# A change to a kernel

A Trainium2 kernel in raw Bass for eight cores. Each change is traced through the code before it is run; then its result is given, and at the end why.

## The inputs

From the reference program:

~~~python
kernel_name = 'mk_seq_postln_d1_jaxref_2048_c16edf'
def setup_inputs(seed: int = 0):
    np.random.seed(seed)
    _w = jnp.asarray
    def _L0_attn_setup():
        import jax, jax.numpy as jnp
        import numpy as np
        N_HEAD = 16
        N_KV_HEAD = 4
        WINDOW = 256
        ROPE_BASE = 10000.0
        def _rotate_half(x):
            h = x.shape[-1] // 2
            return jnp.concatenate([-x[..., h:], x[..., :h]], axis=-1)
        def _rope_cos_sin(T, D):
            inv_freq = 1.0 / ROPE_BASE ** (jnp.arange(0, D, 2, dtype=jnp.float32) / D)
            t = jnp.arange(T, dtype=jnp.float32)
            freqs = t[:, None] * inv_freq[None, :]
            emb = jnp.concatenate([freqs, freqs], axis=-1)
            return (jnp.cos(emb)[None, None], jnp.sin(emb)[None, None])
        def _masks(T, w):
            tq = jnp.arange(T)
            tk = jnp.arange(T)
            causal = tk[None, :] <= tq[:, None]
            i_blk = tq // w * w
            k_start = jnp.maximum(0, i_blk - w // 2)
            upper = tq - (i_blk - k_start)
            local = (tk[None, :] >= k_start[:, None]) & (tk[None, :] <= upper[:, None])
            return (causal, local)
        key = jax.random.key(seed)
        k0, k1, k2, k3, k4 = jax.random.split(key, 5)
        B, T, C = (1, 2048, 2048)
        D = C // N_HEAD
        s = 0.02
        return {'x': jax.random.normal(k0, (B, T, C), dtype=jnp.float32), 'wq': jax.random.normal(k1, (C, N_HEAD * D), dtype=jnp.float32) * s, 'wk': jax.random.normal(k2, (C, N_KV_HEAD * D), dtype=jnp.float32) * s, 'wv': jax.random.normal(k3, (C, N_KV_HEAD * D), dtype=jnp.float32) * s, 'wo': jax.random.normal(k4, (C, C), dtype=jnp.float32) * s}
    _L0_attn_in = _L0_attn_setup()
    def _L0_ffn_setup():
        import jax, jax.numpy as jnp
        import numpy as np
        LN_EPS = 1e-05
        L2_EPS = 1e-12
        def _l2norm(v, axis):
            n = jnp.sqrt(jnp.sum(v * v, axis=axis, keepdims=True))
            return v / jnp.maximum(n, L2_EPS)
        key = jax.random.key(seed)
        ks = jax.random.split(key, 4)
        B, N, D, E, S, H = (8, 2048, 2048, 16, 128, 512)
        x = jax.random.normal(ks[0], (B, N, D), dtype=jnp.float32)
        mu = jax.random.normal(ks[1], (D, E, S), dtype=jnp.float32) / np.sqrt(D)
        W1 = jax.random.normal(ks[2], (E, D, H), dtype=jnp.float32) * np.sqrt(2.0 / D)
        W2 = jax.random.normal(ks[3], (E, H, D), dtype=jnp.float32) * np.sqrt(2.0 / (H + D))
        return {'x': x, 'gamma': jnp.ones((D,), jnp.float32), 'beta': jnp.zeros((D,), jnp.float32), 'mu': mu, 'scale': jnp.ones((1,), jnp.float32), 'W1': W1, 'b1': jnp.zeros((E, H), jnp.float32), 'W2': W2, 'b2': jnp.zeros((E, D), jnp.float32)}
    _L0_ffn_in = _L0_ffn_setup()
    _d = {
        "L0_attn_x": _L0_attn_in["x"],
        "L0_attn_wq": _L0_attn_in["wq"],
        "L0_attn_wk": _L0_attn_in["wk"],
        "L0_attn_wv": _L0_attn_in["wv"],
        "L0_attn_wo": _L0_attn_in["wo"],
        "L0_ffn_gamma": _L0_ffn_in["gamma"],
        "L0_ffn_beta": _L0_ffn_in["beta"],
        "L0_ffn_mu": _L0_ffn_in["mu"],
        "L0_ffn_scale": _L0_ffn_in["scale"],
        "L0_ffn_W1": _L0_ffn_in["W1"],
        "L0_ffn_b1": _L0_ffn_in["b1"],
        "L0_ffn_W2": _L0_ffn_in["W2"],
        "L0_ffn_b2": _L0_ffn_in["b2"],
    }
    _x0 = _d["L0_attn_x"]
    _d["L0_attn_x"] = jax.random.normal(jax.random.fold_in(jax.random.key(seed), 1), (16, 2048, 2048), dtype=_x0.dtype)
    del _x0
    return _d
~~~

## The kernel

This version passes the check below. Parts that the changes do not touch are left out, as marked.

~~~python
import numpy as np
import ml_dtypes
import contextlib
import concourse.bass as bass
import concourse.mybir as mybir
from concourse.bass_utils import run_bass_kernel_spmd
F32 = mybir.dt.float32
BF16 = mybir.dt.bfloat16
F16 = mybir.dt.float16
U8 = mybir.dt.uint8
AF = mybir.ActivationFunctionType
ALU = mybir.AluOpType
AX = mybir.AxisListType
BF = ml_dtypes.bfloat16
T = 2048
C = 2048
NH = 16
NKV = 4
NE = 16
HH = 512
NCH = 16
NELEM = 2
# ... lines 23 to 25 left out
def host_constants():
# ... lines 27 to 36 left out
    return dict(
        cs=np.ascontiguousarray(np.stack([cos.astype(np.float16), sin.astype(np.float16)])),
        tri=np.ascontiguousarray(tri),
        ident=np.eye(128, dtype=BF),
# ... lines 41 to 51 left out
def window_items(i):
    G = i // 2
    outs = [("o", i - 1, nt, dg) for nt in range(2) for dg in range(4)] if i else []
# ... lines 55 to 74 left out
def attention_plan():
# ... lines 76 to 79 left out
    def tick():
# ... lines 81 to 83 left out
        for _, step in due:
# ... lines 85 to 157 left out
    def alone(items):
        for item in items:
            for _ in pieces(item):
# ... lines 161 to 178 left out
    alone([("o", 15, nt, dg) for nt in range(2) for dg in range(4)])
# ... lines 180 to 185 left out
    def new(self, name, n):
        if n <= self.value.get(name, 0):
            return False
        self.value[name] = n
        return True
def build_program():
# ... lines 192 to 194 left out
    IN, MID = "ExternalInput", "Internal"
    d_x = dram("x", [NELEM, T, C], F32, IN)
    d_xT = dram("xT_r", [NELEM * 4, 4, 128, 2048], F32, IN)
    d_qkv = dram("wqkv_r", [NSLAB, 128, 2048], F32, IN)
    d_wo = dram("wo", [C, C], F32, IN)
    d_mu = dram("mu_r", [NE, 128, 2048], F32, IN)
    d_w1 = dram("W1_r", [NE, 4, 128, 2048], F32, IN)
    d_w2 = dram("W2_r", [NE, 4, 128, 2048], F32, IN)
    d_b1 = dram("b1_r", [128, NE * 4], F32, IN)
    d_b2 = dram("b2", [NE, C], F32, IN)
    d_gam = dram("gamma", [1, C], F32, IN)
    d_bet = dram("beta", [1, C], F32, IN)
    d_scale = dram("scale", [1, 1], F32, IN)
    d_cs = dram("cs", [2, 128, T], F16, IN)
    d_tri = dram("tri", [128, 128], BF16, IN)
    d_id = dram("ident", [128, 128], BF16, IN)
    d_out = dram("out", [NELEM, T, C], F32, "ExternalOutput")
    d_x1 = dram("x1sp", [NELEM, T, C], F32, MID)
    d_xln = dram("xlnsp", [NELEM, T, C], BF16, MID)
    d_et = dram("etsp", [NCH, 128, 2048], BF16, MID)
    d_qkvc = dram("wqkv_c", [NSLAB, 128, 2048], BF16, MID)
    d_muc = dram("mu_c", [NE, 128, 2048], BF16, MID)
    d_w1c = dram("w1_c", [NE, 4, 128, 2048], BF16, MID)
    d_w2c = dram("w2_c", [NE, 4, 128, 2048], BF16, MID)
    st = contextlib.ExitStack()
    with st:
# ... lines 221 to 223 left out
        def v(off, dtype, cols):
            esz = {F32: 4, BF16: 2, F16: 2}[dtype]
            assert off % 4 == 0 and off + cols * esz <= TOTAL, (off, cols)
            return AR[:, off:off + cols * esz].bitcast(dtype)
        WO, XT, RING, RP, QB = 0, 65536, 81920, 94208, 102400
        KT, VA, OT, LOC = 120832, 137216, 153856, 170240
        Y, XL, GAM, EB, CONST = 174336, 190720, 194816, 203008, 218880
# ... lines 231 to 253 left out
        ident = v(CONST, BF16, 128)
# ... lines 255 to 262 left out
        rs = v(CONST + 1232, F32, 2)
        nb = v(CONST + 1240, F32, 1)
# ... lines 265 to 277 left out
        RE, RMU, RXL, MISC = 0, 65536, 131072, 196608
        Eg = v(RE, BF16, 32768).rearrange("p (g n c) -> p g n c", g=8, n=16)
        sout = [v(RE + e * 4096, BF16, 2048) for e in range(NE)]
        slab = [v(RMU + i * 4096, BF16, 2048) for i in range(16)]
        mu_pair = [v(RMU + i * 32768, BF16, 16384).rearrange("p (e c s) -> p e c s", e=8, c=16)
                   for i in range(2)]
        siT = [v(RMU + 40960 + i * 8192, BF16, 4096).rearrange("p (c s) -> p c s", c=16)
               for i in range(3)]
        rx = [v(RXL + n * 4096, BF16, 2048) for n in range(NCH)]
        xlnT = [v(212992, BF16, 2048), v(208896, BF16, 2048)]
        etst = v(204800, BF16, 2048)
        hv = [v(MISC + i * 1024, BF16, 512) for i in range(2)]
# ... lines 290 to 296 stand in the diff
        pr16 = [b.bitcast(BF16) for b in pr]
# ... lines 298 to 303 stand in the diff
        slabs = slab_order()
        slab_no = {x: k for k, x in enumerate(slabs)}
# ... lines 306 to 356 left out
        def e_free(i, h):
            H = i * 16 + h
            return 2 * H if h < 2 and i % 4 == 0 else 2 * (H - 1)
        def sl_count(el, j):
            return 16 * (el * (1 + len(range(j, 128, 10)) if j < 10 else el) + 1)
# ... lines 362 to 367 stand in the diff
                 "b_tx", "b_lg", "b_te", "b_dp", "b_ws", "b_th", "b_cb", "b_E", "b_et", "b_si", "b_h", "b_g",
# ... lines 369 to 375 stand in the diff
        S = {n: E(nc.semaphore(n)) for n in names}
        block = E(nc.Block())
        @block.tensor
        def _(e):
# ... lines 380 to 395 left out
            for p in plan:
                if p[0] in "kq":
                    _, G, s, x = p
# ... lines 399 to 402 left out
                    for c in range(4 * x, 4 * x + 4):
                        m = e.matmul(out=pr[b], lhsT=w[:, c * 128:(c + 1) * 128],
                                     rhs=xT[:, c * 512:(c + 1) * 512], start=c == 0, stop=c == NCH - 1)
                    if x == 3:
                        m.then_inc(S["pr"], 1)
                elif p[0] == "v":
                    _, G, kv, a = p
                    b = bank(p[:-1])
                    w = slab_in(G, "v", kv)
                    for c in range(NCH):
                        if c % 4 == 0 and new(f"D_xT{c // 4}", 16 * (G + 1)):
                            e.wait_ge(S[f"D_xT{c // 4}"], 16 * (G + 1))
                        m = e.matmul(out=pr[b][:, a * 128:(a + 1) * 128],
                                     lhsT=xT[:, c * 512 + a * 128:c * 512 + (a + 1) * 128],
                                     rhs=w[:, c * 128:(c + 1) * 128], start=c == 0, stop=c == NCH - 1)
                    if a == 3:
                        m.then_inc(S["pr"], 1)
                elif p[0] == "s":
                    _, i, h, ch = p
# ... lines 422 to 436 left out
                elif p[0] == "pv":
                    _, i, h, q = p
# ... lines 439 to 449 left out
                    for j in range(end + 1):
                        o = j * 256 + (128 if q and j <= 2 * w else 0)
                        m = e.matmul(out=ob[q][:, 0:129], lhsT=eb[:, o:o + 128], rhs=vaug[:, j, kv, 0:129],
                                     start=j == 0, stop=j == end)
                    if w > 0 and q == 0:
                        m = e.matmul(out=ob[q][:, 256:385], lhsT=lc[0], rhs=vaug[:, 2 * w - 1, kv, 0:129],
                                     start=True, stop=True)
                    elif w > 0:
                        o = (2 * w - 1) * 256 + 128
                        e.matmul(out=ob[q][:, 256:385], lhsT=eb[:, o:o + 128], rhs=vaug[:, 2 * w - 1, kv, 0:129],
                                 start=True, stop=False)
                        m = e.matmul(out=ob[q][:, 256:385], lhsT=lc[1], rhs=vaug[:, 2 * w, kv, 0:129],
                                     start=False, stop=True)
                    m.then_inc(S["pv"], 1)
                elif p[0] == "t":
                    _, i, pair = p
                    val = 2 * (i * 16 + pair * 2 + 1) + 2
# ... lines 467 to 469 left out
                    for x in range(4):
                        m = e.transpose(pr16[b][:, x * 128:(x + 1) * 128],
                                        osv[pair % 2][:, x * 128:(x + 1) * 128], ident)
                    m.then_inc(S["pr"], 1)
                elif p[0] == "o":
                    _, i, nt, dg, x = p
# ... lines 476 to 478 left out
                    for h in range(4 * x, 4 * x + 4):
                        if new("oT", i * 8 + h // 2 + 1):
                            e.wait_ge(S["oT"], i * 8 + h // 2 + 1)
                        m = e.matmul(out=pr[b], lhsT=oT[i % 2][:, nt, h, :],
                                     rhs=wo[h][:, dg * 512:(dg + 1) * 512], start=h == 0, stop=h == NH - 1)
                    if x == 3:
                        m.then_inc(S["pr"], 1)
                elif p[0] == "m" and p[2] < 2:
                    _, e_, hf = p
                    n = mu_no["m", e_]
                    b = bank(p[:-1])
                    if new("musq", 2 * n - 1 + hf):
                        e.wait_ge(S["musq"], 2 * n - 1 + hf)
                    for c in range(8):
                        m = e.matmul(out=pr[b][:, 0:128], lhsT=ones, rhs=musq[:, c * 128:(c + 1) * 128],
                                     start=hf == 0 and c == 0, stop=hf == 1 and c == 7)
                    m.then_inc(S["pr" if hf else "mu1"], 1)
            for el in range(NELEM):
                def turn_x(n, hf):
                    if new(f"D_rx{n}", 16 * (2 * el + 1)):
                        e.wait_ge(S[f"D_rx{n}"], 16 * (2 * el + 1))
                    if n > 0:
                        if new("b_xt", el * 32 + (n - 1) * 2 + hf + 1):
                            e.wait_ge(S["b_xt"], el * 32 + (n - 1) * 2 + hf + 1)
# ... lines 503 to 510 stand in the diff
                    m.then_inc(S["b_tx"], 1)
                def logits(n, pair):
# ... lines 513 to 515 left out
                    for j in range(pair * 8, pair * 8 + 8):
                        if new(f"D_sl{j}", sl_count(el, j)):
                            e.wait_ge(S[f"D_sl{j}"], sl_count(el, j))
                    if n > 0:
                        val = el * 32 + (n - 1) * 2 + pair + 1
                        if new("b_E", val):
# ... lines 522 to 527 stand in the diff
                                         lhsT=xlnT[n % 2][:, c * 128:(c + 1) * 128],
                                         rhs=mu_pair[pair][:, s * 4:s * 4 + 4, c, :],
                                         start=c == 0, stop=c == NCH - 1)
                    m.then_inc(S["b_lg"], 1)
                def turn_e(n, hf):
                    val = el * 32 + n * 2 + hf + 1
# ... lines 534 to 537 left out
                            e.wait_ge(S["b_et"], val - 2)
                    elif el == 0:
# ... lines 540 to 545 stand in the diff
                                        Eg[:, s // 2, n, (s % 2) * 128:(s % 2 + 1) * 128], ident)
                    m.then_inc(S["b_te"], 1)
                def disp(gp, cp):
                    b = cp % 2
                    n_ = el * 64 + gp * 8 + cp
                    val = el * 32 + (32 if gp > 3 else 31)
                    if new("b_E", val):
                        e.wait_ge(S["b_E"], val)
                    if gp == 0 and cp < 2:
                        if new("b_xt", el * 32 + 32):
                            e.wait_ge(S["b_xt"], el * 32 + 32)
                    elif new("b_si", n_ - 1):
                        e.wait_ge(S["b_si"], n_ - 1)
                    for s in range(2):
                        c = cp * 2 + s
                        for n in range(NCH):
                            m = e.matmul(out=ob[b][:, s * 256:(s + 1) * 256],
                                         lhsT=rx[n][:, c * 128:(c + 1) * 128], rhs=Eg[:, gp, n, :],
                                         start=n == 0, stop=n == NCH - 1)
                    m.then_inc(S["b_dp"], 1)
                def w1(e_):
# ... lines 567 to 592 stand in the diff
                        e.wait_ge(S["b_g"], el * 16 + e_ + 1)
                    if e_ == 0 and new("b_et", el * 32 + 32):
                        e.wait_ge(S["b_et"], el * 32 + 32)
                    if e_ == 0 and new("b_E", el * 32 + 32):
                        e.wait_ge(S["b_E"], el * 32 + 32)
                    for c in range(4):
                        k = e_ * 8 + 4 + c
                        if new(f"D_sl{k % 10}", w_count(el, k)):
                            e.wait_ge(S[f"D_sl{k % 10}"], w_count(el, k))
                        for dg in range(4):
                            if e_ > 0 and new("b_so", (el * 16 + e_ - 1) * 4 + dg + 1):
                                e.wait_ge(S["b_so"], (el * 16 + e_ - 1) * 4 + dg + 1)
                            m = e.matmul(out=so[dg], lhsT=hT[e_ % 2][:, c * 128:(c + 1) * 128],
                                         rhs=slab[k % 10][:, dg * 512:(dg + 1) * 512], start=c == 0, stop=c == 3)
                        m.then_inc(S["b_ws"], 1)
                turn_x(0, 0)
                turn_x(0, 1)
                for n in range(NCH):
                    if n + 1 < NCH:
                        turn_x(n + 1, 0)
                    logits(n, 0)
                    if n + 1 < NCH:
# ... lines 615 to 619 left out
                        turn_e(n - 1, 1)
                for cp in range(8):
# ... lines 622 to 654 stand in the diff
                        m.then_inc(S["b_cb"], 1)
        @block.scalar
        def _(e):
            new = Passed().new
            e.wait_ge(S["const"], 1)
            for p in plan:
                if p[0] in "kq" and p[-1] == 3:
# ... lines 662 to 667 left out
                    e.activation(out=qraw[(r - 1) % 2], in_=pr[(n - 1) % 2], func=AF.Copy).then_inc(S["qraw"], 1)
                elif p[0] == "v" and p[-1] == 3:
                    _, G, kv, _a = p
# ... lines 671 to 675 left out
                    e.activation(out=vaug[:, g * 4:g * 4 + 4, kv, 0:128],
                                 in_=pr[(n - 1) % 2].rearrange("p (t d) -> p t d", t=4),
                                 func=AF.Copy).then_inc(S["vst"], 1)
                elif p[0] == "s":
                    _, i, h, ch = p
# ... lines 681 to 691 left out
                elif p[0] == "t":
                    _, i, pair = p
# ... lines 694 to 698 left out
                    e.activation(out=oT[i % 2][:, :, pair * 2:pair * 2 + 2, :],
                                 in_=pr16[(n - 1) % 2][:, 0:512].rearrange("p (a h d) -> p a h d", a=2, h=2),
                                 func=AF.Copy).then_inc(S["oT"], 1)
                elif p[0] == "ln2":
                    _, i, nt = p
                    el, n, L = i // 8, (i % 8) * 2 + nt, ln_no[i, nt]
                    e.wait_ge(S["nb"], L)
                    e.activation(out=yv[nt], in_=yv[nt], func=AF.Identity, bias=nb,
                                 scale=rs[:, 0:1]).then_inc(S["yn"], 1)
                    e.wait_ge(S["yn"], L)
                    e.dma_start(out=d_x1[el, n * 128:(n + 1) * 128, :], in_=yv[nt]).then_inc(S[f"D_x1st{nt}"], 16)
# ... lines 710 to 715 left out
            for el in range(NELEM):
                def expo(n, pair):
                    val = el * 32 + n * 2 + pair + 1
# ... lines 719 to 722 left out
                    if el and new("b_cb", el * 64):
                        e.wait_ge(S["b_cb"], el * 64)
                    e.activation(out=Eg[:, pair * 4:pair * 4 + 4, n, :],
                                 in_=sc[pair].rearrange("p (g c) -> p g c", g=4), func=AF.Exp,
                                 bias=negS, scale=rn[el][:, n:n + 1],
                                 accum_out=rsp[:, n, pair:pair + 1]).then_inc(S["b_E"], 1)
                def evict_e(n, hf):
# ... lines 730 to 735 stand in the diff
                        if new("b_cs", el * 32 + n * 2):
                            e.wait_ge(S["b_cs"], el * 32 + n * 2)
                    e.activation(out=etst[:, hf * 1024:(hf + 1) * 1024], in_=pr16[hf],
                                 func=AF.Copy).then_inc(S["b_et"], 1)
                def evict_d(gp, cp):
                    n = el * 64 + gp * 8 + cp + 1
                    if new("b_dp", n):
                        e.wait_ge(S["b_dp"], n)
                    if gp < 3 and new("b_lg", el * 32 + 32):
                        e.wait_ge(S["b_lg"], el * 32 + 32)
                    if gp > 2 and new("b_ws", el * 128 + (2 * (gp - 3) + 1) * 8 + 4):
                        e.wait_ge(S["b_ws"], el * 128 + (2 * (gp - 3) + 1) * 8 + 4)
                    e.activation(out=siT[gp % 3][:, cp * 2:cp * 2 + 2, :],
                                 in_=ob[cp % 2].rearrange("p (c s) -> p c s", c=2),
                                 func=AF.Copy).then_inc(S["b_si"], 1)
                def evict_h(e_):
                    if new("b_ws", el * 128 + e_ * 8 + 4):
                        e.wait_ge(S["b_ws"], el * 128 + e_ * 8 + 4)
                    if new("b_csi", el + 1):
# ... lines 755 to 761 stand in the diff
                        e.wait_ge(S["b_th"], el * 16 + e_ + 1)
                    if e_ >= 2 and new("b_ws", el * 128 + (e_ - 1) * 8):
# ... lines 764 to 782 stand in the diff
                        evict_e(n - 1, 0)
                    expo(n, 1)
                    if n:
                        evict_e(n - 1, 1)
                for cp in range(8):
# ... lines 788 to 808 stand in the diff
            nd = 0
            e.memset(mhalf, -0.5)
# ... lines 811 to 818 left out
            def ln_stats(L, s6):
                nonlocal nd
                if new("yn", L - 1):
                    e.wait_ge(S["yn"], L - 1)
# ... lines 823 to 835 left out
            def ln_bias(L):
                e.wait_ge(S["pow"], L)
                e.tensor_scalar(out=nb, in0=mv[:, 0:1], scalar1=rs[:, 0:1], scalar2=-1.0,
                                op0=ALU.mult, op1=ALU.mult).then_inc(S["nb"], 1)
# ... lines 840 to 856 left out
            for p in plan:
                if p[0] in "kq" and p[-1] == 3:
                    kind, G, s, _ = p
# ... lines 860 to 881 left out
                elif p[0] == "pv":
                    _, i, h, q = p
                    H, w, pair, r = i * 16 + h, i % 8, h // 2, rec[q]
                    blk = osv[pair % 2][:, (q * 2 + h % 2) * 128:(q * 2 + h % 2 + 1) * 128]
                    P = i * 8 + pair
                    e.wait_ge(S["pv"], 2 * H + q + 1)
                    free = pr_no["t", (P - 2) // 8, (P - 2) % 8] if P >= 2 else 0
                    if w == 0:
                        e.reciprocal(out=r[:, 0:1], in_=ob[q][:, 128:129]).then_inc(S["dv"], 1)
# ... lines 891 to 894 left out
                        e.tensor_scalar(out=blk, in0=ob[q][:, 0:128], scalar1=r[:, 0:1], scalar2=2.0,
                                        op0=ALU.mult, op1=ALU.mult).then_inc(S["os"], 1)
                    else:
                        e.reciprocal(out=r, in_=ob[q][:, 128:385:256]).then_inc(S["dv"], 1)
                        nd += 1
                        e.wait_ge(S["dv"], nd)
                        e.tensor_scalar(out=gpv[q], in0=ob[q][:, 0:128], scalar1=r[:, 0:1], scalar2=None,
# ... lines 902 to 906 left out
                        e.scalar_tensor_tensor(out=blk, in0=ob[q][:, 256:384], scalar=r[:, 1:2], in1=gpv[q],
                                               op0=ALU.mult, op1=ALU.add).then_inc(S["os"], 1)
                elif p[0] == "o" and p[-1] == 3:
                    _, i, nt, dg, _x = p
                    n, R = pr_no[p[:-1]], res_no[p[:-1]]
                    y = yv[nt][:, dg * 512:(dg + 1) * 512]
                    if new("pr", n):
                        e.wait_ge(S["pr"], n)
                    if new(f"D_y{nt}", 16 * (i + 1)):
                        e.wait_ge(S[f"D_y{nt}"], 16 * (i + 1))
                    e.tensor_tensor(out=y, in0=pr[(n - 1) % 2], in1=y, op=ALU.add).then_inc(S["res"], 1)
                    e.wait_ge(S["res"], R)
                    e.bn_stats(out=st6[:, dg * 6:(dg + 1) * 6], in_=y).then_inc(S["dv"], 1)
# ... lines 920 to 924 left out
                elif p[0] == "ln3":
                    _, i, nt = p
                    el, n, L = i // 8, (i % 8) * 2 + nt, ln_no[i, nt]
                    e.wait_ge(S["yn"], L)
# ... lines 929 to 932 left out
                    e.scalar_tensor_tensor(out=xlv, in0=yv[nt], scalar=rs[:, 1:2], in1=gamv, op0=ALU.mult,
# ... lines 934 to 943 left out
                elif p[0] == "m":
                    _, e_, hf = p
                    n = mu_no["m", e_]
                    if hf < 2:
                        if new("D_muld", 16 * n):
                            e.wait_ge(S["D_muld"], 16 * n)
                        if hf:
# ... lines 951 to 953 left out
                        x = mus[:, hf * 1024:(hf + 1) * 1024]
# ... lines 955 to 966 left out
                                        op=ALU.mult).then_inc(S["mus"], 1)
                elif p[0] == "end":
# ... lines 969 to 975 stand in the diff
                    if n > 1:
                        if new("b_lg", el * 32 + (n - 2) * 2 + 2):
                            e.wait_ge(S["b_lg"], el * 32 + (n - 2) * 2 + 2)
# ... lines 979 to 988 stand in the diff
                    val = el * 32 + n * 2 + hf + 1
                    if new("b_et", val):
                        e.wait_ge(S["b_et"], val)
# ... lines 992 to 999 stand in the diff
                        copy_x(n + 1, 1)
# ... lines 1001 to 1003 left out
                sum_e(NCH - 1, 0)
                sum_e(NCH - 1, 1)
# ... lines 1006 to 1015 left out
                nd += 1
                e.wait_ge(S["dv"], nd)
                e.reciprocal(out=rsi, in_=rtmp).then_inc(S["b_rsi"], 1)
                for e_ in range(NE):
                    val = el * 128 + e_ * 8 + 8
                    if new("b_ws", val):
                        e.wait_ge(S["b_ws"], val)
                    e.wait_ge(S[f"D_b2{e_ % 2}"], 16 * (el * 8 + e_ // 2 + 1))
                    for dg in range(4):
                        e.tensor_tensor(out=sout[e_][:, dg * 512:(dg + 1) * 512], in0=so[dg],
                                        in1=b2v[e_ % 2][:, dg * 512:(dg + 1) * 512],
                                        op=ALU.add).then_inc(S["b_so"], 1)
                e.wait_ge(S["b_rsi"], el + 1)
                L0 = N_LN + el * 16
                for n in range(NCH):
# ... lines 1031 to 1041 stand in the diff
                        e.bn_stats(out=s6[:, dg * 6:(dg + 1) * 6], in_=y).then_inc(S["dv"], 1)
                        nd += 1
                        if n and dg == 0:
                            ln_stats(L0 + n, (st6, st6b)[(n - 1) % 2])
# ... lines 1046 to 1051 stand in the diff
            new = Passed().new
            e.wait_ge(S["const"], 1)
# ... lines 1054 to 1071 left out
            for p in plan:
# ... lines 1073 to 1085 left out
                elif p[0] == "s" and p[3] == chunks(p[1] % 8) - 1:
                    _, i, h, ch = p
# ... lines 1088 to 1103 left out
                elif p[0] == "ln1":
                    L = ln_no[p[1:]]
                    e.wait_ge(S["stat"], L)
                    e.tensor_tensor(out=rs, in0=pw, in1=mhalf, op=ALU.pow).then_inc(S["pow"], 1)
# ... lines 1108 to 1122 left out
                elif p[0] == "m" and p[2] == 2 and p[1] + 1 < NE and p[1] != 3:
# ... lines 1124 to 1129 left out
            for L in range(N_LN + 1, N_LN + 33):
                e.wait_ge(S["stat"], L)
                e.tensor_tensor(out=rs, in0=pw, in1=mhalf, op=ALU.pow).then_inc(S["pow"], 1)
        @block.sync
        def _(e):
            new = Passed().new
            e.dma_start(out=ident, in_=d_id).then_inc(S["D_const"], 16)
# ... lines 1137 to 1163 left out
            def load_y(i, nt):
                el, n = i // 8, (i % 8) * 2 + nt
                e.dma_start(out=yv[nt], in_=d_x[el, n * 128:(n + 1) * 128, :]).then_inc(S[f"D_y{nt}"], 16)
            def load_mu_slab(el, j):
                e.dma_start(out=slab[j], in_=d_muc[j]).then_inc(S[f"D_sl{j}"], 16)
            def load_xln(el, n):
                e.dma_start(out=rx[n], in_=d_xln[el, n * 128:(n + 1) * 128, :]).then_inc(S[f"D_rx{n}"], 16)
            for p in plan:
# ... lines 1172 to 1181 left out
                elif p[0] == "ln3":
                    _, i, nt = p
                    el, n, L = i // 8, (i % 8) * 2 + nt, ln_no[i, nt]
                    e.wait_ge(S["xg"], L)
                    if i < 15:
                        e.wait_ge(S[f"D_x1st{nt}"], 16 * (i + 1))
# ... lines 1188 to 1193 left out
                elif p[0] == "end":
# ... lines 1195 to 1197 left out
                    for j in range(9):
                        load_mu_slab(0, j)
                    e.wait_ge(S["pv"], 512)
                    for j in range(9, 16):
                        load_mu_slab(0, j)
                    e.wait_ge(S["D_xlst"], 16 * 16)
                    for n in range(5):
                        load_xln(0, n)
# ... lines 1206 to 1209 left out
            for nt in range(2):
                e.wait_ge(S[f"D_x1st{nt}"], 256)
            for n in range(5, NCH):
                load_xln(0, n)
            for el in range(NELEM):
                def store_et(n):
                    e.wait_ge(S["b_et"], el * 32 + n * 2 + 2)
                    e.dma_start(out=d_et[n], in_=etst).then_inc(S["D_etst"], 16)
                for n in range(NCH - 1):
                    store_et(n)
                def load_w(k):
                    e_, s = k // 8, k % 8
                    src = d_w1c[e_, s] if s < 4 else d_w2c[e_, s - 4]
                    if k < 10:
                        if new("b_lg", el * 32 + 32):
                            e.wait_ge(S["b_lg"], el * 32 + 32)
                        if new("D_pre", 512):
                            e.wait_ge(S["D_pre"], 512)
                    elif new("b_ws", el * 128 + k - 9):
                        e.wait_ge(S["b_ws"], el * 128 + k - 9)
                    e.dma_start(out=slab[k % 10], in_=src).then_inc(S[f"D_sl{k % 10}"], 16)
# ... lines 1231 to 1273 stand in the diff
def _stage_weights(inputs):
    def f32(name):
# ... lines 1276 to 1280 left out
    w1 = f32("L0_ffn_W1").reshape(NE, 4, 4, 128, HH).transpose(0, 1, 3, 2, 4)
    w = dict(
        wqkv_r=np.ascontiguousarray(qkv),
        wo=np.ascontiguousarray(f32("L0_attn_wo")),
        mu_r=np.ascontiguousarray(cols(f32("L0_ffn_mu").reshape(C, NE * 128), NE)),
        W1_r=np.ascontiguousarray(w1.reshape(NE, 4, 128, 2048)),
        W2_r=np.ascontiguousarray(f32("L0_ffn_W2").reshape(NE, 4, 128, 2048)),
        b1_r=np.ascontiguousarray(f32("L0_ffn_b1").reshape(NE * 4, 128).T),
# ... lines 1289 to 1291 left out
        scale=np.ascontiguousarray(f32("L0_ffn_scale").reshape(1, 1)),
# ... lines 1293 to 1309 left out
~~~

## The check

Each version is built for the chip and then run in the instruction-level simulator with its race detector on. The run must end, and the outputs must be finite and agree with the reference within bounds. A version can fail by a data race, a semaphore race, a deadlock, NaN or inf, wrong values, a read of memory that it has not written, or a refusal by the build. The simulator fills memory that was never written with NaN and refuses most reads of bytes that still belong to an earlier tile. The race detector takes semaphore waits and drains, with what follows from them, as order. Queue order serves between TensorE's matmuls and transposes, except in the row-tile case below; on another engine it does not order a compute instruction's write after an earlier compute instruction's read, whatever the distance. It also counts as data races, when nothing orders them, two engines on one PSUM bank and 32-partition quadrant, reads included; two matmuls from different row tiles of one tiling mode into one bank and quadrant; and two Pool instructions in which different Q7 cores both read or both write the same 16 partitions, the cores being counted from each operand's start partition. A wait on an engine's compute instruction covers its earlier compute instructions. Most reads of SBUF or PSUM bytes last written under another tensor's name are refused, padding included.

## Change 1, to the kernel above

~~~diff
--- before.py
+++ after.py
@@ -290,7 +290,8 @@
         hT = [v(MISC + 2048 + i * 1024, BF16, 512) for i in range(2)]
         b2v = [v(MISC + 4096 + i * 8192, F32, 2048) for i in range(2)]
         csp = v(217088, F32, 256).rearrange("p (n s) -> p n s", s=16)
-        y2 = [v(MISC + i * 8192, F32, 2048) for i in range(2)]
+        y2 = [v(o, F32, 2048) for o in (RMU + 40960, RMU + 57344, RMU + 49152, RMU + 32768,
+                                        MISC + 8192, MISC)]
         sc = [E(nc.psum_tensor(f"sc{i}", [128, 1024], F32)).ap() for i in range(2)]
         ob = [E(nc.psum_tensor(f"ob{i}", [128, 512], F32)).ap() for i in range(2)]
         pr = [E(nc.psum_tensor(f"pr{i}", [128, 512], F32)).ap() for i in range(2)]
@@ -298,6 +299,8 @@
         ob16 = [b.bitcast(BF16) for b in ob]
         hp = sc[0][:, 0:512]
         hpT = sc[0][:, 512:1024].bitcast(BF16)
+        hp_of = [hp] * 15 + [ob[0]]
+        hpT_of = [hpT] * 15 + [ob16[1]]
         so = [sc[1][:, 0:512], sc[1][:, 512:1024], pr[0], pr[1]]
         grp = [[sc[0][:, 0:512], sc[0][:, 512:1024], ob[0], ob[1]], so]
         plan = attention_plan()
@@ -362,6 +365,10 @@
         def w_count(el, k):
             j = k % 10
             return 16 * (el * (1 + len(range(j, 128, 10))) + 1 + k // 10 + 1)
+        def row_buf(n):
+            return n % 4 if n < 14 else n - 10
+        def row_count(el, n):
+            return 16 * (el * (4, 4, 3, 3, 1, 1)[row_buf(n)] + (n // 4 if n < 14 else 0) + 1)
         names = ["const", "sc", "pv", "pr", "mu1", "exp", "qraw", "vst", "oT", "musqrt", "yn",
                  "rt", "rope", "os", "res", "stat", "nb", "xg", "xl", "mv2", "musq", "mus", "dv",
                  "mask", "pow", "rnp", "rn",
@@ -369,7 +376,8 @@
                  "b_xt", "b_cs", "b_csi", "b_rsi", "b_so", "b_cy",
                  "D_const", "D_gb", "D_wo", "D_cs", "D_xlst", "D_pre", "D_muld", "D_must", "D_etst"]
         names += [f"D_xT{x}" for x in range(4)] + [f"D_y{x}" for x in range(2)]
-        names += [f"D_x1st{x}" for x in range(2)] + [f"D_b2{x}" for x in range(2)] + [f"D_out{x}" for x in range(2)]
+        names += [f"D_x1st{x}" for x in range(2)] + [f"D_b2{x}" for x in range(2)]
+        names += [f"D_row{x}" for x in range(6)] + [f"D_out{x}" for x in range(6)]
         names += [f"D_ringc{x}" for x in range(NRING)] + [f"D_ring{x}" for x in range(NRING)]
         names += [f"D_cst{x}" for x in range(NRING)]
         names += [f"D_sl{x}" for x in range(16)] + [f"D_rx{x}" for x in range(16)]
@@ -503,8 +511,8 @@
                     elif el == 0:
                         if new("os", 512):
                             e.wait_ge(S["os"], 512)
-                    elif new("b_cy", el * 64):
-                        e.wait_ge(S["b_cy"], el * 64)
+                    elif new("b_cy", el * 64 - 4):
+                        e.wait_ge(S["b_cy"], el * 64 - 4)
                     for c in range(8):
                         o = (hf * 8 + c) * 128
                         m = e.transpose(ob16[hf][:, c * 128:(c + 1) * 128], rx[n][:, o:o + 128], ident)
@@ -522,6 +530,8 @@
                             e.wait_ge(S["b_E"], val)
                     elif el == 0 and new("exp", N_S):
                         e.wait_ge(S["exp"], N_S)
+                    elif el and new("b_cy", el * 64 - 4 + 2 * pair):
+                        e.wait_ge(S["b_cy"], el * 64 - 4 + 2 * pair)
                     for c in range(NCH):
                         for s in range(2):
                             m = e.matmul(out=sc[pair][:, s * 512:(s + 1) * 512],
@@ -540,6 +550,8 @@
                         name, last = pr_freed(N_PR + 1 + hf)
                         if new(name, last):
                             e.wait_ge(S[name], last)
+                    elif new("b_cy", el * 64):
+                        e.wait_ge(S["b_cy"], el * 64)
                     for k in range(8):
                         s = hf * 8 + k
                         m = e.transpose(pr16[hf][:, k * 128:(k + 1) * 128],
@@ -567,26 +579,25 @@
                     gp, x = e_ // 2, e_ % 2
                     if new("b_si", el * 64 + gp * 8 + 8):
                         e.wait_ge(S["b_si"], el * 64 + gp * 8 + 8)
-                    if e_ > 0:
-                        if new("b_h", el * 16 + e_):
-                            e.wait_ge(S["b_h"], el * 16 + e_)
+                    if 0 < e_ < 15 and new("b_h", el * 16 + e_):
+                        e.wait_ge(S["b_h"], el * 16 + e_)
                     for q in range(4):
                         k = e_ * 8 + q
                         if new(f"D_sl{k % 10}", w_count(el, k)):
                             e.wait_ge(S[f"D_sl{k % 10}"], w_count(el, k))
                         for a in range(4):
                             c = q * 4 + a
-                            m = e.matmul(out=hp, lhsT=siT[gp % 3][:, c, x * 128:(x + 1) * 128],
+                            m = e.matmul(out=hp_of[e_], lhsT=siT[gp % 3][:, c, x * 128:(x + 1) * 128],
                                          rhs=slab[k % 10][:, a * 512:(a + 1) * 512],
                                          start=c == 0, stop=c == NCH - 1)
                         m.then_inc(S["b_ws"], 1)
                 def turn_h(e_):
                     if new("b_h", el * 16 + e_ + 1):
                         e.wait_ge(S["b_h"], el * 16 + e_ + 1)
-                    if e_ > 0 and new("b_g", el * 16 + e_):
+                    if 0 < e_ < 15 and new("b_g", el * 16 + e_):
                         e.wait_ge(S["b_g"], el * 16 + e_)
                     for c in range(4):
-                        m = e.transpose(hpT[:, c * 128:(c + 1) * 128], hv[e_ % 2][:, c * 128:(c + 1) * 128], ident)
+                        m = e.transpose(hpT_of[e_][:, c * 128:(c + 1) * 128], hv[e_ % 2][:, c * 128:(c + 1) * 128], ident)
                     m.then_inc(S["b_th"], 1)
                 def w2(e_):
                     if new("b_g", el * 16 + e_ + 1):
@@ -622,33 +633,33 @@
                     disp(0, cp)
                     if cp < 2:
                         turn_e(NCH - 1, cp)
-                for e_ in range(NE):
+                for e_ in range(14):
                     nxt = e_ // 2 + 1
                     cp = e_ % 2 * 4
                     w1(e_)
-                    if nxt < 8:
-                        disp(nxt, cp)
+                    disp(nxt, cp)
                     turn_h(e_)
-                    if nxt < 8:
-                        disp(nxt, cp + 1)
+                    disp(nxt, cp + 1)
+                    disp(nxt, cp + 2)
+                    disp(nxt, cp + 3)
                     w2(e_)
-                    if nxt < 8:
-                        disp(nxt, cp + 2)
-                        disp(nxt, cp + 3)
+                w1(14)
+                w1(15)
+                turn_h(14)
+                turn_h(15)
+                w2(14)
+                w2(15)
                 for n in range(NCH):
                     for dg in range(4):
                         if new(f"D_rx{n}", 16 * (2 * el + 2)):
                             e.wait_ge(S[f"D_rx{n}"], 16 * (2 * el + 2))
-                        if new("b_so", el * 64 + 64):
-                            e.wait_ge(S["b_so"], el * 64 + 64)
-                        if n == 0:
-                            if new("b_g", el * 16 + 16):
-                                e.wait_ge(S["b_g"], el * 16 + 16)
-                            if new("b_si", el * 64 + 64):
-                                e.wait_ge(S["b_si"], el * 64 + 64)
-                        elif n > 1 and new("b_cy", el * 64 + (n - 2) * 4 + dg + 1):
+                        if n > 1 and new("b_cy", el * 64 + (n - 2) * 4 + dg + 1):
                             e.wait_ge(S["b_cy"], el * 64 + (n - 2) * 4 + dg + 1)
                         for s in range(NE):
+                            if n == 1 and new("b_so", el * 64 + 61 + dg):
+                                e.wait_ge(S["b_so"], el * 64 + 61 + dg)
+                            if new("b_so", el * 64 + s * 4 + dg + 1):
+                                e.wait_ge(S["b_so"], el * 64 + s * 4 + dg + 1)
                             m = e.matmul(out=grp[n % 2][dg], lhsT=rx[n][:, s * 128:(s + 1) * 128],
                                          rhs=sout[s][:, dg * 512:(dg + 1) * 512],
                                          start=s == 0, stop=s == NE - 1)
@@ -730,6 +741,8 @@
                     val = el * 32 + n * 2 + hf + 1
                     if new("b_te", val):
                         e.wait_ge(S["b_te"], val)
+                    if n == 0 and el and new("D_out4", row_count(0, 14)):
+                        e.wait_ge(S["D_out4"], row_count(0, 14))
                     if n > 0:
                         if new("D_etst", 16 * (el * 16 + n)):
                             e.wait_ge(S["D_etst"], 16 * (el * 16 + n))
@@ -755,7 +768,9 @@
                         e.wait_ge(S["b_csi"], el + 1)
                     if e_ >= 2 and new("b_th", el * 16 + e_ - 1):
                         e.wait_ge(S["b_th"], el * 16 + e_ - 1)
-                    e.activation(out=hv[e_ % 2], in_=hp, func=AF.Copy,
+                    if el and new("D_out5", row_count(0, 15)):
+                        e.wait_ge(S["D_out5"], row_count(0, 15))
+                    e.activation(out=hv[e_ % 2], in_=hp_of[e_], func=AF.Copy,
                                  scale=csi[:, e_:e_ + 1]).then_inc(S["b_h"], 1)
                 def gelu(e_):
                     if new("b_th", el * 16 + e_ + 1):
@@ -764,19 +779,16 @@
                         e.wait_ge(S["b_ws"], el * 128 + (e_ - 1) * 8)
                     for c in range(4):
                         m = e.activation(out=hT[e_ % 2][:, c * 128:(c + 1) * 128],
-                                         in_=hpT[:, c * 128:(c + 1) * 128], func=AF.Gelu,
+                                         in_=hpT_of[e_][:, c * 128:(c + 1) * 128], func=AF.Gelu,
                                          bias=b1v[:, e_ * 4 + c:e_ * 4 + c + 1])
                     m.then_inc(S["b_g"], 1)
                 def norm(n):
                     L = N_LN + el * 16 + n + 1
                     e.wait_ge(S["nb"], L)
-                    e.activation(out=y2[n % 2], in_=y2[n % 2], func=AF.Identity, bias=nb,
-                                 scale=rs[:, 0:1]).then_inc(S["yn"], 1)
+                    y = y2[row_buf(n)]
+                    e.activation(out=y, in_=y, func=AF.Identity, bias=nb, scale=rs[:, 0:1]).then_inc(S["yn"], 1)
                     e.wait_ge(S["yn"], L)
-                    e.dma_start(out=d_out[el, n * 128:(n + 1) * 128, :], in_=y2[n % 2]).then_inc(S[f"D_out{n % 2}"], 16)
-                if el:
-                    for x in range(2):
-                        e.wait_ge(S[f"D_out{x}"], 128 * el)
+                    e.dma_start(out=d_out[el, n * 128:(n + 1) * 128, :], in_=y).then_inc(S[f"D_out{row_buf(n)}"], 16)
                 for n in range(NCH):
                     expo(n, 0)
                     if n:
@@ -788,21 +800,23 @@
                     evict_d(0, cp)
                     if cp < 2:
                         evict_e(NCH - 1, cp)
-                for e_ in range(NE):
+                for e_ in range(14):
                     nxt = e_ // 2 + 1
                     cp = e_ % 2 * 4
                     evict_h(e_)
-                    if nxt < 8:
-                        evict_d(nxt, cp)
+                    evict_d(nxt, cp)
                     gelu(e_)
-                    if nxt < 8:
-                        evict_d(nxt, cp + 1)
-                        evict_d(nxt, cp + 2)
-                        evict_d(nxt, cp + 3)
+                    evict_d(nxt, cp + 1)
+                    evict_d(nxt, cp + 2)
+                    evict_d(nxt, cp + 3)
+                evict_h(14)
+                evict_h(15)
+                gelu(14)
+                gelu(15)
                 for n in range(NCH):
                     norm(n)
-            for x in range(2):
-                e.wait_ge(S[f"D_out{x}"], 128 * NELEM)
+            for n in range(10, NCH):
+                e.wait_ge(S[f"D_out{row_buf(n)}"], row_count(1, n))
         @block.vector
         def _(e):
             new = Passed().new
@@ -969,7 +983,7 @@
                     token_norms(0)
             token_norms(1)
             for el in range(NELEM):
-                def copy_x(n, hf):
+                def copy_x(n, hf, el=el):
                     val = el * 32 + n * 2 + hf + 1
                     if new("b_tx", val):
                         e.wait_ge(S["b_tx"], val)
@@ -979,10 +993,8 @@
                     elif el == 0:
                         if new("mask", 256):
                             e.wait_ge(S["mask"], 256)
-                    else:
-                        for x in range(2):
-                            if new(f"D_out{x}", 128 * el):
-                                e.wait_ge(S[f"D_out{x}"], 128 * el)
+                    elif n == 1 and new("D_out4", row_count(0, 14)):
+                        e.wait_ge(S["D_out4"], row_count(0, 14))
                     e.tensor_copy(out=xlnT[n % 2][:, hf * 1024:(hf + 1) * 1024],
                                   in_=ob16[hf]).then_inc(S["b_xt"], 1)
                 def sum_e(n, hf):
@@ -992,8 +1004,9 @@
                     e.tensor_reduce(out=csp[:, n, hf * 8:hf * 8 + 8],
                                     in_=etst[:, hf * 1024:(hf + 1) * 1024].rearrange("p (s q) -> p s q", s=8),
                                     axis=AX.X, op=ALU.add).then_inc(S["b_cs"], 1)
-                copy_x(0, 0)
-                copy_x(0, 1)
+                if el == 0:
+                    copy_x(0, 0)
+                    copy_x(0, 1)
                 for n in range(NCH):
                     if n + 1 < NCH:
                         copy_x(n + 1, 0)
@@ -1031,11 +1044,11 @@
                     s6 = (st6, st6b)[n % 2]
                     for dg in range(4):
                         val = el * 64 + n * 4 + dg + 1
-                        y = y2[n % 2][:, dg * 512:(dg + 1) * 512]
+                        y = y2[row_buf(n)][:, dg * 512:(dg + 1) * 512]
                         if new("b_cb", val):
                             e.wait_ge(S["b_cb"], val)
                         if dg == 0:
-                            e.wait_ge(S[f"D_y{n % 2}"], 256 + 16 * (el * 8 + n // 2 + 1))
+                            e.wait_ge(S[f"D_row{row_buf(n)}"], row_count(el, n))
                         e.scalar_tensor_tensor(out=y, in0=grp[n % 2][dg], scalar=rsi[:, n:n + 1], in1=y,
                                                op0=ALU.mult, op1=ALU.add).then_inc(S["b_cy"], 1)
                         e.wait_ge(S["b_cy"], val)
@@ -1046,6 +1059,9 @@
                         if n and dg == 1:
                             ln_bias(L0 + n)
                 ln_stats(L0 + NCH, st6b)
+                if el == 0:
+                    copy_x(0, 0, 1)
+                    copy_x(0, 1, 1)
                 ln_bias(L0 + NCH)
         @block.gpsimd
         def _(e):
@@ -1231,43 +1247,63 @@
                 def load_b2(e_):
                     e.dma_start(out=b2v[e_ % 2],
                                 in_=d_b2[e_:e_ + 1, :].partition_broadcast(128)).then_inc(S[f"D_b2{e_ % 2}"], 16)
+                def load_et(n):
+                    e.dma_start(out=rx[n], in_=d_et[n]).then_inc(S[f"D_rx{n}"], 16)
+                def load_row(n):
+                    e.dma_start(out=y2[row_buf(n)],
+                                in_=d_x1[el, n * 128:(n + 1) * 128, :]).then_inc(S[f"D_row{row_buf(n)}"], 16)
                 for k in range(10):
                     load_w(k)
                 store_et(NCH - 1)
                 e.wait_ge(S["D_etst"], 256 * (el + 1))
                 e.wait_ge(S["b_cs"], el * 32 + 32)
+                if el:
+                    e.wait_ge(S["D_out4"], row_count(0, 14))
+                    e.wait_ge(S["D_out5"], row_count(0, 15))
                 load_b2(0)
                 load_b2(1)
                 for e_ in range(NE):
-                    for s in range(8):
-                        k = e_ * 8 + s + 10
-                        if e_ == 13 and s == 4:
+                    for k in range(e_ * 8 + 10, min(e_ * 8 + 18, 128)):
+                        load_w(k)
+                        if k == 118:
                             e.wait_ge(S["b_dp"], el * 64 + 64)
-                            for n in range(NCH):
-                                e.dma_start(out=rx[n], in_=d_et[n]).then_inc(S[f"D_rx{n}"], 16)
-                        if k < 128:
-                            load_w(k)
+                            load_et(0)
+                            load_row(0)
                     if e_ + 2 < NE:
                         e.wait_ge(S["b_so"], (el * 16 + e_) * 4 + 4)
                         load_b2(e_ + 2)
-                e.wait_ge(S["b_ws"], el * 128 + 128)
-                if el == 0:
-                    for j in range(16):
+                load_et(1)
+                load_row(1)
+                load_et(2)
+                if new("b_ws", el * 128 + 124):
+                    e.wait_ge(S["b_ws"], el * 128 + 124)
+                load_row(2)
+                load_et(3)
+                if new("b_ws", el * 128 + 128):
+                    e.wait_ge(S["b_ws"], el * 128 + 128)
+                load_row(3)
+                for n in range(NCH):
+                    if n + 4 < NCH:
+                        load_et(n + 4)
+                    if el == 0 and n < 8:
+                        load_mu_slab(1, n)
+                    if n == 8:
+                        e.wait_ge(S["b_so"], el * 64 + 64)
+                        load_row(14)
+                        load_row(15)
+                    if el == 0:
+                        e.wait_ge(S["b_cb"], n * 4 + 4)
+                        load_xln(1, n)
+                    if n < 10 or el == 0 and n < 14:
+                        e.wait_ge(S[f"D_out{row_buf(n)}"], row_count(el, n))
+                    if n < 10:
+                        load_row(n + 4)
+                    elif el == 0 and n < 14:
+                        j = {10: 12, 11: 8, 12: 10, 13: 14}[n]
                         load_mu_slab(1, j)
-                e.wait_ge(S["b_so"], el * 64 + 64)
-                for n in range(NCH + 1):
-                    if n >= 1 and el == 0:
-                        e.wait_ge(S["b_cb"], n * 4)
-                        load_xln(1, n - 1)
-                    if n == 0:
-                        for m in range(2):
-                            e.dma_start(out=y2[m], in_=d_x1[el, m * 128:(m + 1) * 128, :]).then_inc(S[f"D_y{m}"], 16)
-                    elif n >= 1 and n + 1 < NCH:
-                        m = n + 1
-                        e.wait_ge(S[f"D_out{m % 2}"], 16 * (el * 8 + (m - 2) // 2 + 1))
-                        e.dma_start(out=y2[m % 2], in_=d_x1[el, m * 128:(m + 1) * 128, :]).then_inc(S[f"D_y{m % 2}"], 16)
-            for x in range(2):
-                e.wait_ge(S[f"D_out{x}"], 128 * NELEM)
+                        load_mu_slab(1, j + 1)
+            for n in range(10, NCH):
+                e.wait_ge(S[f"D_out{row_buf(n)}"], row_count(1, n))
             for x in range(4):
                 e.wait_ge(S[f"D_xT{x}"], 128)
     return nc
~~~

### Trace

1. Hunks in the diff's order.
- `y2` grows from two row buffers to six: slots 0 to 3 at RMU+40960, +57344, +49152, +32768, slots 4 and 5 at MISC+8192 and MISC.
- `hp_of` and `hpT_of`: expert 15 uses `ob[0]` and `ob16[1]`; the others keep the two banks of `sc[0]`.
- `row_buf`, `row_count`, and semaphores `D_row0..5`, `D_out0..5`.
- `turn_x`, `logits` and `turn_e` waits on `b_cy` are split by bank.
- `w1` and `turn_h` take the new banks; their `b_h` and `b_g` waits are skipped for expert 15.
- The tensor expert loop runs to 13, all four `disp` calls come before `w2`, then the tail is `w1(14) w1(15) turn_h(14) turn_h(15) w2(14) w2(15)`. Combine waits on `b_so` are split.
- Scalar: `evict_e`, `evict_h`, `gelu`, `norm` and the tail order `evict_h(14) evict_h(15) gelu(14) gelu(15)`.
- Vector: `copy_x(0, .)` of element 1 moves forward; rows use `row_buf`.
- Sync: loads of `d_et`, rows and mu slabs are re-timed.

2. Slot bytes. RMU is 65536, so slot 0 is 106496..114688 (`siT[0]`), slot 1 is 122880..131072 (`siT[2]`), slot 2 is 114688..122880 (`siT[1]`), slot 3 is 98304..106496 (slabs 8 and 9). Slot 4 is 204800..212992 (`etst`, `xlnT[1]`, parts of both `b2v`), and slot 5 is 196608..204800 (`hv`, `hT`, half of `b2v[0]`). No new bytes are claimed. The semaphore list grows by ten. `NRING` is not printed, but the printed names come to about 125 before the ring names, against 256 in the Trainium skill's overview.

3. Main loop, tensor and scalar, el = 0. Trip e_ = 0: `w1(0)` gives `b_ws` 1..4; `evict_h(0)` waits 4. `disp(1, 0)` waits `b_si` 7, set before. `turn_h(0)` waits `b_h` 1. Then `disp(1, 1..3)` each wait for the eviction two back, and `evict_d(1, 0)` precedes `gelu(0)` on the scalar side, which waits `b_th` 1. `disp(1, 2)` waits `b_si` 9, that is `evict_d(1, 0)`, and `disp(1, 3)` waits 10, `evict_d(1, 1)`, which needs only `gelu(0)` and `b_dp` 10. Does moving `w2` after the four disps close a cycle? `w2(0)` waits `b_g` 1, and `gelu(0)` needs only `b_th`, so it does not.

4. Trip e_ = 12: `disp(7, 0..3)`; `evict_d(7, .)` waits `b_ws` (2*4+1)*8+4 = 76, the end of `w1(9)`. That is long past, and `siT[1]` last held gp 4, read by `w1(8)` and `w1(9)`. Trip 13 ends with `b_ws` 112 and `b_dp` 64. This part runs.

5. Sync up to k = 121. `load_w(118)` waits `b_ws` 109, the first increment of `w2(13)`; `w1(13)` ended at 108, so `siT[0]` has no reader left and `load_row(0)` into slot 0 is safe. `load_et(0)` overwrites `rx[0]` after `b_dp` 64, when every dispatch has read it. Both close.

6. The new banks for expert 15. `w1(15)` writes `ob[0]`; `if new("b_si", el * 64 + gp * 8 + 8)` with gp = 7 was already waited at 64 by `w1(14)`, so `evict_d(7, 6)` has left `ob[0]`. While it writes, `evict_h(14)` reads `hp`, in another bank. `ob16[1]` was released by `evict_d(7, 7)`, also within 64. No collision here.

7. Tail count of `b_ws`, which `w1` raises once per q and `w2` once per c. Tensor order gives:
- `w1(14)`: 113..116, slabs k = 112..115.
- `w1(15)`: 117..120, slabs k = 120..123.
- `turn_h(14)` and `turn_h(15)`: no `b_ws`.
- `w2(14)`: 121..124, slabs k = 116..119.
- `w2(15)`: 125..128, slabs k = 124..127.

Which waits were written for the old order, k = value - 1? There are two places: `load_w` and `evict_h`.

8. `load_w(k)` waits `el * 128 + k - 9` for k - 10 to be consumed. k = 125 waits 116 and replaces k = 115, consumed at 116: right. k = 126 waits 117 and writes `slab[6]`, which holds k = 116. That slab is now read only at 121, by `w2(14)`. k = 127 waits 118 and replaces k = 117, read at 122. `w2(14)` waits `D_sl6` only for `w_count(el, 116)`, a lower count. So `load_w(126)` is not ordered with that read. This is a data race if `w2(14)` is ever reached.

9. Is `w2(14)` reached? `evict_h(e_)` still has
`if new("b_ws", el * 128 + e_ * 8 + 4):` / `e.wait_ge(S["b_ws"], el * 128 + e_ * 8 + 4)`.
No hunk changes it. `evict_h(14)` waits 116: met by `w1(14)`, giving `b_h` 15. `evict_h(15)` waits 15*8+4 = 124. The scalar queue's earlier `b_ws` waits are at most 116 here, so `new` returns true and the wait is emitted.

10. Who can bring `b_ws` from 120 to 124? Only `w2(14)`. It stands after `turn_h(15)` on the tensor queue. `turn_h(15)` has `if new("b_h", el * 16 + e_ + 1)`, that is `b_h` 16, which is raised only by the activation in `evict_h(15)`. That activation sits behind the wait for 124. `turn_h(14)` passes on `b_h` 15 and `b_g` 14, so the tensor engine stops exactly at `turn_h(15)`.

Could another instruction help? `gelu(14)` is behind `evict_h(15)` on the scalar queue, and `w2(14)` also needs `b_g` 15 from it. No other printed instruction raises `b_ws`, and each increment is one. The cycle is closed in element 0 on every schedule.

11. The remaining engines come to rest. Sync passes `load_w(127)` at 118, then `load_et(1)`, `load_row(1)` (slot 1, last read by `w1(11)`) and `load_et(2)`, and stops at `b_ws` 124. Vector stops at `b_ws` 120 for e_ = 14, which is met by `w1(15)`. This value too belongs to the old order: 120 now means `w1(15)` ended, not `w2(14)`. It would read `so` before `w2(14)` writes it, giving `sout[14]` from expert 13's sums.

12. Correction to the weight of step 11. The vector engine really gets past 120, since 120 is reached. It reads `so[0..3]` after `w2(13)` finished at 112 and adds `b2v[0]`, loaded for expert 14. Its reads of these banks precede any further write that executes, because `w2(14)` never runs. So the misplaced read meets no conflicting later access before the stop. Likewise the write of `slab[6]` from step 8 never meets its reader. The reads that do execute were ordered by 112 and by the slab waits.

13. Later hunks: the element 1 waits, `copy_x(0, ., 1)`, the mu slab reloads and the row rotation all lie after the stop in element 0 and are not reached. Their settlement does not change the result.

14. Ranking. Certain on every schedule is the cycle `evict_h(15)` (`b_ws` 124), `w2(14)`, `turn_h(15)` (`b_h` 16), `evict_h(15)`. The slab 6 and 7 overwrite and the early vector read of `so` are real faults, but their conflicting partner is `w2(14)`, which is never executed. The forecast is a deadlock in element 0.

Verdict before the run: it deadlocks (chance of passing: 2 in 100).

### Result

The version deadlocked.

~~~text
DeadlockException: Deadlock detected!
simulate(): machine quiescent with 5 timeline(s) still parked — deadlock:
  Core 0: PE waits for ACT, ACT waits for PE.
  Core 0: PE is stuck at I-21486 (EventSemaphore, just before kernel.py:600): b_h (Sem137) is 15 and must be >= 16. ACT I-31190 (Activation, kernel.py:773) would add 1, but comes 1 instruction after I-31189, where ACT is stuck; 16 more instructions would add to it.
  Core 0: ACT is stuck at I-31189 (EventSemaphore, just before kernel.py:773): b_ws (Sem131) is 120 and must be >= 124. PE I-21500 (Matmult, kernel.py:616) would add 1, but comes 14 instructions after I-21486, where PE is stuck; 135 more instructions would add to it.
  Core 0: SP is stuck at I-41560 (EventSemaphore, just before kernel.py:1253): b_ws (Sem131) is 120 and must be >= 124. PE I-21500 (Matmult, kernel.py:616) would add 1, but comes 14 instructions after I-21486, where PE is stuck; 135 more instructions would add to it.
  Core 0: DVE is stuck at I-37680 (EventSemaphore, just before kernel.py:1038): b_ws (Sem131) is 120 and must be >= 128. PE I-21500 (Matmult, kernel.py:616) would add 1, but comes 14 instructions after I-21486, where PE is stuck; 135 more instructions would add to it.
  Core 0: PL is stuck at I-40529 (EventSemaphore, just before kernel.py:1148): stat (Sem115) is 32 and must be >= 33. DVE I-37717 (TensorScalarPtr, kernel.py:848) would add 1, but comes 37 instructions after I-37680, where DVE is stuck; 31 more instructions would add to it.
~~~

## Trying a fix

Steps 9 and 10 found this: PE lacks `b_h` 16, ACT lacks `b_ws` 124. `evict_h(15)` must wait 120. Steps 8 and 11 name the same slip: `load_w(126)` and `load_w(127)` need 121 and 122, the vector engine's expert 14 needs 124.

~~~diff
--- before.py
+++ after.py
@@ -763,6 +763,7 @@
                                  func=AF.Copy).then_inc(S["b_si"], 1)
                 def evict_h(e_):
-                    if new("b_ws", el * 128 + e_ * 8 + 4):
-                        e.wait_ge(S["b_ws"], el * 128 + e_ * 8 + 4)
+                    val = el * 128 + (120 if e_ == 15 else e_ * 8 + 4)
+                    if new("b_ws", val):
+                        e.wait_ge(S["b_ws"], val)
                     if new("b_csi", el + 1):
                         e.wait_ge(S["b_csi"], el + 1)
@@ -1031,5 +1032,5 @@
                 e.reciprocal(out=rsi, in_=rtmp).then_inc(S["b_rsi"], 1)
                 for e_ in range(NE):
-                    val = el * 128 + e_ * 8 + 8
+                    val = el * 128 + (124 if e_ == 14 else e_ * 8 + 8)
                     if new("b_ws", val):
                         e.wait_ge(S["b_ws"], val)
@@ -1242,6 +1243,6 @@
                         if new("D_pre", 512):
                             e.wait_ge(S["D_pre"], 512)
-                    elif new("b_ws", el * 128 + k - 9):
-                        e.wait_ge(S["b_ws"], el * 128 + k - 9)
+                    elif new("b_ws", el * 128 + k - (5 if k > 125 else 9)):
+                        e.wait_ge(S["b_ws"], el * 128 + k - (5 if k > 125 else 9))
                     e.dma_start(out=slab[k % 10], in_=src).then_inc(S[f"D_sl{k % 10}"], 16)
                 def load_b2(e_):
~~~

`w1(15)` reaches 120 without the scalar engine, so `evict_h(15)` frees `turn_h(15)` and `w2(14)`. The loads of k = 126 and 127 wait only for `w2(14)`, which needs neither; `w2(15)` needs `b_so` 60, given after 124. No bytes are added. The risk is a fault in what was never reached: row slots, mu slabs, the early `copy_x(0, ., 1)`. The printed waits for these hold on a recount, but left-out lines stay unchecked. Chance of passing: 84 in 100.

The patched version passed the check.

The pass confirms that `evict_h(15)` can wait for 120. It tests neither the `load_w` nor the vector hunk alone, and the patched version was not run on a chip. The patch cures the fault. `load_row(2)` could wait for 120 and `load_row(3)` for 124. "`w1(15)` reaches 120 without the scalar engine" is false: it needs `b_si` 64 from `evict_d(7, 7)`.

## Why change 1 failed

The rule is in the code: a wait's value must not be reached before the increment that it stands for, and nothing needed to reach it may itself depend on what follows the wait. `evict_h(15)` broke the second part: 124 is the end of `w2(14)`, which stands behind `turn_h(15)` and so behind `evict_h(15)` itself. `load_w` and the vector wait broke the first. In the earlier kernel each `w2(e_)` preceded `w1(e_ + 1)`, so the formulas counted right.

A chip would hang as well: the Trainium skill's page "Debugging Trainium Hangs" names an unsatisfiable set of semaphore waits as a cause.

The trace in hindsight. The trace's forecast of a deadlock was right. Steps 9 and 10 decided it, on the counts listed in step 7.

Step 2 is false: "the printed names come to about 125"; without the ring names they come to 108.

Step 7 is false: "There are two places"; the vector engine's `el * 128 + e_ * 8 + 8` also kept the old order, as did sync's `el * 128 + 124`, whose count now belongs to `w2(14)` and is later than slot 2 needs.

Step 11 is false: "Vector stops at `b_ws` 120"; it stops at 128, as step 12 partly corrects.

The slab overwrite of step 8 and the early read of step 11 were never met by their partners; no run showed them as races. The patched version has neither: loads 126 and 127 wait for 121 and 122, and the vector engine waits for 124. The ring count rests on an unprinted `NRING`.

To carry over. When producing instructions that share one counting semaphore are reordered, recount every wait on it and every index derived from its old order, on each engine; here `evict_h`, the vector wait and `load_w` all encoded the old sequence.
